# A change to a kernel

A Trainium2 kernel in raw Bass. Each change is traced through the code before it is run; then its result is given, and at the end why.

## The inputs

From the reference program:

~~~python
kernel_name = 'mk_decoder_postln_d1_seqx_r4_95dfd9'
~~~

The reference program's inputs, by name, type and shape:

~~~text
x: float32 [16, 256, 512]
ctx_2048: float32 [16, 256, 512]
L0_attn_Wq: float32 [512, 512]
L0_attn_Wk: float32 [512, 512]
L0_attn_Wv: float32 [512, 512]
L0_attn_Wo: float32 [512, 512]
L0_attn_bo: float32 [512]
L0_attn_lq1: float32 [16]
L0_attn_lq2: float32 [16]
L0_attn_lk1: float32 [16]
L0_attn_lk2: float32 [16]
L0_xattn_decay: float32 [1, 16, 1]
L0_ffn_W_fc: float32 [2048, 512]
L0_ffn_W_proj: float32 [512, 2048]
~~~

## The kernel

This version passes the check below. Parts that the changes do not touch are left out, as marked.

~~~python
from contextlib import ExitStack
import concourse.bass as bass
from concourse import mybir
import numpy as np
F32 = mybir.dt.float32
F32R = mybir.dt.float32r
BF16 = mybir.dt.bfloat16
I32 = mybir.dt.int32
ALU = mybir.AluOpType
ACT = mybir.ActivationFunctionType
AX = mybir.AxisListType.X
P = 128
B, S, D = 16, 256, 512
T = B * S
SB = 512
NSB = T // SB
TT = SB // P
KC = D // P
H = 16
HD = D // H
QD = HD // 2
LANES = P // H
G = SB // LANES
HID = 2048
HC = HID // P
WGROUP = 64
FMAX = float(np.finfo(np.float32).max)
FEPS = float(np.finfo(np.float32).eps)
LN_EPS = 1e-5
LAM_INIT = 0.8 - 0.6 * float(np.exp(-0.3 * 12))
QSCALE = float(QD) ** -0.5
SCAN_SCALE = 2.0 ** -20
SCAN_CLAMP = 2.0 ** 59
SCAN_VAR_MAX = FMAX / D * SCAN_SCALE ** 2
RSQRT_MAGIC = 1597463007.0
RSQRT_STEPS = 10
def at(i, per, k):
    return i * per + k
def later(i):
    return not (isinstance(i, int) and i == 0)
def weight_rows(m, ap):
    return ap.rearrange("p (x s) -> p s x", s=2) if m < 2 else ap.rearrange("p (s x) -> p s x", s=2)
def program(nc, x_in, ctx_in, wq, wk, wv, wo, bo, lq1, lq2, lk1, lk2, decay, w_fc, w_proj, out):
    x_t = x_in.rearrange("b s d -> (b s) d").rearrange("(i t p) d -> i p t d", i=NSB, p=P)
    ctx_t = ctx_in.rearrange("b s d -> (b s) d").rearrange("(i t p) d -> i p t d", i=NSB, p=P)
    out_t = out.rearrange("b s d -> (b s) d").rearrange("(i t p) d -> i p t d", i=NSB, p=P)
    fc_t = w_fc.rearrange("(i r p) d -> i p r d", i=NSB, p=P)
    proj_t = w_proj.rearrange("(b p) (i n) -> i p b n", p=P, i=NSB)
    q_scr = nc.dram_tensor("q_scr", [NSB, D, SB], F32, kind="Internal").ap()
    k_scr = nc.dram_tensor("k_scr", [NSB, D, SB], F32, kind="Internal").ap()
    v_scr = nc.dram_tensor("v_scr", [NSB, D, SB], F32, kind="Internal").ap()
    d_scr = nc.dram_tensor("d_scr", [P, H * G], F32, kind="Internal").ap()
    o_scr = nc.dram_tensor("o_scr", [NSB, D, SB], F32, kind="Internal").ap()
    wo_scr = nc.dram_tensor("wo_scr", [2, P, KC, D], F32, kind="Internal").ap()
    w1_scr = nc.dram_tensor("w1_scr", [P, KC, HID], F32, kind="Internal").ap()
    w2_scr = nc.dram_tensor("w2_scr", [P, HC, D], F32, kind="Internal").ap()
    with ExitStack() as stack:
        def sem(name):
            return stack.enter_context(nc.semaphore(name))
# ... lines 60 to 63 left out
        def restart():
            for r in "xyzc":
                spot[r] = region[r]
        def sb(r, name, shape, dt):
            size = int(np.prod(shape[1:])) * (2 if dt == BF16 else 4)
            where = spot[r]
            spot[r] += (size + 31) // 32 * 32
            return nc.alloc_sbuf_tensor_at(name, shape, dt, offset=where)
# ... lines 72 to 76 left out
        lexp = sb("s", "lexp", [P, 2], F32)
        lam = sb("s", "lam", [P, 1], F32)
# ... lines 79 to 95 left out
        wh = sb("x", "wh", [P, 3, KC, D], F32R)
        wl = sb("x", "wl", [P, 3, KC, D], F32R)
# ... lines 98 to 100 left out
        f_sb = sb("x", "f_sb", [P, 3, SB], F32)
# ... lines 102 to 108 left out
        k2 = sb("c", "k2", [P, 2 * H, G], F32)
        v2 = sb("c", "v2", [P, HD, G], F32)
# ... lines 111 to 114 left out
        o_sb = sb("c", "o_sb", [P, HD, G], F32)
# ... lines 116 to 118 left out
        wo_st = sb("z", "wo_st", [P, 2, KC, D], F32R)
# ... lines 120 to 122 left out
        ot = sb("x", "ot", [P, KC, SB], F32)
# ... lines 124 to 142 left out
        ps_f = stack.enter_context(nc.psum_tensor("ps_f", [P, 2, 512], F32))
        ps_s = stack.enter_context(nc.psum_tensor("ps_s", [P, 4, 512], F32))
        ps_o = stack.enter_context(nc.psum_tensor("ps_o", [P, 512], F32))
        ps_t = stack.enter_context(nc.psum_tensor("ps_t", [P, 512], F32))
        id_set = sem("id_set")
        const_ok = sem("const_ok")
        lam_ld, lam_step, lam_exp = sem("lam_ld"), sem("lam_step"), sem("lam_exp")
        wraw_ld, wtr_ps, wtr_hi, wtr_lo, wo_wr = (sem(n) for n in ("wraw_ld", "wtr_ps", "wtr_hi", "wtr_lo", "wo_wr"))
# ... lines 151 to 156 left out
        f_wr = [sem(f"f_wr{n}") for n in range(3)]
        qbd_ld = sem("qbd_ld")
        k2_ld, v2_ld, dbd_ld = sem("k2_ld"), sem("v2_ld"), sem("dbd_ld")
        d_wr, o_wr = sem("d_wr"), sem("o_wr")
# ... lines 161 to 177 left out
        ot_ld, xb_ld, cx_ld = sem("ot_ld"), sem("xb_ld"), sem("cx_ld")
# ... lines 179 to 201 left out
        out_wr = sem("out_wr")
        O_STEPS = 2 + RSQRT_STEPS
        N_STEPS_LN = 2 + RSQRT_STEPS
        N_STEPS = 3 + RSQRT_STEPS
        M_STEPS = 1 + RSQRT_STEPS
        def weight_part(m, k, w, part):
            dst = w[:, m, k, :] if m < 3 else wo_st[:, part, k, :]
            return dst.rearrange("p (s x) -> p s x", s=2)
        def rsqrt(step, y, x, t1, t2):
            step(nc.vector.tensor_scalar(y.bitcast(I32), x.bitcast(I32), -0.5, RSQRT_MAGIC, ALU.mult, ALU.add))
            for _ in range(3):
                step(nc.vector.tensor_tensor(t1, y, y, ALU.mult))
                step(nc.vector.scalar_tensor_tensor(out=t2, in0=t1, scalar=-0.5, in1=x, op0=ALU.mult, op1=ALU.mult))
                step(nc.vector.scalar_tensor_tensor(out=y, in0=t2, scalar=1.5, in1=y, op0=ALU.add, op1=ALU.mult))
        CUTS_2 = [0, 5, 10, 15, 20, 29, 33, 37, 42, 46, 51, 55, 60, 64]
        CUTS_1 = [0, 0, 0, 7, 13, 20, 26, 33, 39, 46, 52, 58, 64]
        CUTS_M = [0, 5, 10, 16, 21, 26, 32, 37, 42, 48, 53, 58, 64]
        W_FIRST = (7, 8)
        W_SECOND = (1, 2)
        def mix_bank(c):
            return ps_s[:, 0, :] if c % 2 == 0 else ps_o[:]
        def x_bank(t):
            return ps_t[:] if t % 2 == 0 else ps_f[:, 0, :]
        def phase_a(eng, body):
            for i in range(3):
                body(i, i >= 2, i >= 1, False)
            with eng.Fori(3, NSB) as i:
                body(i, True, True, True)
        LAG = 3
        AT_CTX = [1, 2, 3, 4]
        AT_PROJ = [4, 5, 6, 7]
        AT_SCAN = [9, 10, 11, 12]
        def phase_b(eng, body):
            body(0, True, False)
            with eng.Fori(1, NSB - 1) as i:
                body(i, True, True)
            body(NSB - 1, False, True)
        block = stack.enter_context(nc.Block())
        @block.sync
        def _(sp):
            for m, w in enumerate((wq, wk, wv, wo)):
                sp.dma_start(w_raw[:, m, :, :], w.rearrange("(c p) d -> p c d", p=P)).then_inc(wraw_ld, 16)
            for n, l in enumerate((lq1, lk1, lq2, lk2)):
                sp.dma_start(lvec[:, n, :], l.rearrange("(a n) -> a n", a=1).to_broadcast([P, QD])).then_inc(lam_ld, 16)
            dec_v = decay.rearrange("a (k q) c -> q (a c) k", q=4)
            for q in range(4):
                sp.dma_start(dec[32 * q:32 * (q + 1), :], dec_v[q].to_broadcast([32, KC]),
                             allow_slow_non_contiguous=True).then_inc(dec_ld, 16)
            sp.dma_start(xa[:], x_t[0]).then_inc(xa_ld, 16)
            for part in range(2):
                sp.wait_ge(wtr_hi, 16)
                sp.wait_ge(wtr_lo, 16)
                sp.dma_start(wo_scr[part], wo_st[:, part, :, :].bitcast(F32)).then_inc(wo_wr, 16)
            def hold(*waits):
                for n, (signal, value) in enumerate(waits):
                    if n and not isinstance(value, int):
                        sp.sem_inc(passed, 1)
                    sp.wait_ge(signal, value)
            def f_written(i, chunks):
                return [(f_wr[n % 3], at(i, 64, 16 * (n // 3 + 1))) for n in chunks]
            def q_load(i, s):
                for t in range(LANES):
                    sp.dma_start(qbd[H * t:H * (t + 1), t, :, :],
                                 q_scr[i, s * 256:(s + 1) * 256, t * G:(t + 1) * G].rearrange("(a d) g -> d a g", d=QD)
                                 ).then_inc(qbd_ld, 16)
            def k2_load(i):
                for t in range(LANES):
                    sp.dma_start(k2[H * t:H * (t + 1), :, :],
                                 k_scr[i, :, t * G:(t + 1) * G].rearrange("(h d) g -> d h g", d=QD)
                                 ).then_inc(k2_ld, 16)
            def v2_load(i):
                hold(*([(av_ps, at(i, 4, 0))] if later(i) else []),
                     *f_written(i, (9, 10, 11)))
                for t in range(LANES):
                    sp.dma_start(v2[H * t:H * (t + 1), :, :],
                                 v_scr[i, :, t * G:(t + 1) * G].rearrange("(h e) g -> h e g", e=HD)
                                 ).then_inc(v2_ld, 16)
            def first_half_load(i):
                hold((s_ps, at(i, 4, 0)) if later(i) else (zeroed, 2), *f_written(i, (0, 1, 5, 6, 7)))
                q_load(i, 0)
                k2_load(i)
            def second_half_load(i):
                hold((s_ps, at(i, 4, 2)), *f_written(i, (2, 3)))
                q_load(i, 1)
            def diff_move(i):
                hold((s_diff, at(i, 2, 2)))
                sp.dma_start(d_scr, diff[:].rearrange("p h g -> p (h g)")).then_inc(d_wr, 16)
                hold((d_wr, at(i, 16, 16)))
                for t in range(LANES):
                    sp.dma_start(dbd[H * t:H * (t + 1), t, :, :],
                                 d_scr[H * t:H * (t + 1), :].rearrange("a (h g) -> h a g", g=G)
                                 ).then_inc(dbd_ld, 16)
            def o_write(i):
                hold((o_done, i + 1))
                for t in range(LANES):
                    sp.dma_start(o_scr[i, :, t * G:(t + 1) * G].rearrange("(a e) g -> a e g", e=HD),
                                 o_sb[H * t:H * (t + 1), :, :]).then_inc(o_wr, 16)
            def w2_write(i):
                for r in range(2):
                    hold((wt_ev, at(i, 4, r + 3)))
                    sp.dma_start(w2_scr[:, bass.ds(i * 2 + r, 1), :],
                                 w_st[:, r:r + 1, :]).then_inc(wt_wr[r], 16)
            def body(i, do_2, do_1, do_o, last=False):
                if do_2:
                    v2_load(i - 2)
                if not later(i):
                    sp.dma_start(w_in[:].rearrange("p (r d) -> p r d", d=D), fc_t[i]).then_inc(wt_ld, 16)
                if not last:
                    hold((xt_ps, at(i, 4, 4)))
                    sp.dma_start(xa[:], x_t[i + 1]).then_inc(xa_ld, 16)
                if do_1:
                    first_half_load(i - 1)
                if later(i):
                    hold((wt_ps, at(i, 4, 0)))
                    sp.dma_start(w_in[:].rearrange("p (r d) -> p r d", d=D), fc_t[i]).then_inc(wt_ld, 16)
                    w2_write(i - 1)
                if do_o:
                    o_write(i - 3)
                if do_2:
                    diff_move(i - 2)
                if do_1:
                    second_half_load(i - 1)
                hold((wt_ps, at(i, 4, 2)))
                sp.dma_start(w_in[:].rearrange("p (b n) -> p b n", b=4), proj_t[i]).then_inc(wt_ld, 16)
                for r in range(2):
                    hold((wt_ev, at(i, 4, r + 1)))
                    sp.dma_start(w1_scr[:, :, bass.ds(i * 256 + r * P, P)],
                                 w_st[:, r, :].rearrange("p (k h) -> p k h", k=KC)).then_inc(wt_wr[r], 16)
            for i in range(3):
                body(i, i >= 2, i >= 1, False)
            with sp.Fori(3, NSB - 1) as i:
                body(i, True, True, True)
            body(NSB - 1, True, True, True, last=True)
            w2_write(NSB - 1)
            hold((f_ps, at(NSB, 12, 0)), *f_written(NSB - 1, (9, 10, 11)), *((w, at(NSB, 32, 0)) for w in wt_wr),
                 (wo_wr, 32), (o_wr, 128))
            sp.dma_start(cx[:], ctx_t[0]).then_inc(cx_ld, 16)
            sp.dma_start(ot[:], o_scr[0].rearrange("(c p) t -> p c t", p=P)).then_inc(ot_ld, 16)
            sp.dma_start(woh[:].bitcast(F32), wo_scr[0]).then_inc(wo_ld, 16)
            sp.dma_start(wol[:].bitcast(F32), wo_scr[1]).then_inc(wo_ld, 16)
            sp.dma_start(bob[:], bo.rearrange("(a n) -> a n", a=1).to_broadcast([P, D])).then_inc(bo_ld, 16)
            sp.dma_start(xb[:], x_t[0]).then_inc(xb_ld, 16)
            v2_load(NSB - 2)
            o_write(NSB - 3)
            first_half_load(NSB - 1)
            diff_move(NSB - 2)
            def load_first(i):
                sp.dma_start(ot[:], o_scr[i].rearrange("(c p) t -> p c t", p=P)).then_inc(ot_ld, 16)
                sp.dma_start(cx[:], ctx_t[i]).then_inc(cx_ld, 16)
            second_half_load(NSB - 1)
            v2_load(NSB - 1)
            hold((s_ps, at(NSB, 4, 0)))
            sp.dma_start(w1[:].bitcast(F32), w1_scr).then_inc(w1_ld, 16)
            o_write(NSB - 2)
# ... lines 356 to 363 left out
            def body_b(i, prep, fin):
                if fin:
                    hold((o2_done, at(i, TT, 0)))
                    sp.dma_start(out_t[i - 1], res[:]).then_inc(out_wr, 16)
                if prep:
                    hold((ot_hi, i + 2), (ot_lo, i + 2), (cx_ps, at(i, TT, 2 * TT)))
                    load_first(i + 2)
                    hold((x2_done, at(i, TT, 2 * TT)))
                    sp.dma_start(xb[:], x_t[i + 2]).then_inc(xb_ld, 16)
# ... lines 373 to 381 left out
        def _(pe):
            pe.wait_ge(id_set, 2)
            pe.wait_ge(wraw_ld, 64)
            for n in range(16):
                if n >= 4:
                    pe.wait_ge(wtr_hi, n - 3)
                    pe.wait_ge(wtr_lo, n - 3)
                for c in range(KC):
                    last = nc.tensor.transpose(ps_s[:, n % 4, c * P:(c + 1) * P],
                                               w_raw[:, n // 4, c, (n % 4) * P:(n % 4 + 1) * P], ident[:])
                last.then_inc(wtr_ps, 1)
            pe.wait_ge(wtr_hi, 16)
            pe.wait_ge(wtr_lo, 16)
            def x_transpose(i, t):
                if t == 0:
# ... lines 397 to 405 left out
                for k in range(KC):
                    last = nc.tensor.transpose(x_bank(t)[:, k * P:(k + 1) * P], xa[:, t, k * P:(k + 1) * P], ident[:])
                last.then_inc(xt_ps, 1)
            def project(i, n, beside):
                if n >= 2 or later(i):
# ... lines 411 to 415 left out
                for k in range(KC):
# ... lines 417 to 420 left out
                    if k == KC - 1:
                        last.then_inc(f_ps, 1)
                    beside(k)
            def scores(i, c, first, end):
                if first == 0:
                    if c % 2 == 0:
                        pe.wait_ge(qbd_ld, at(i, 256, 128 * (c // 2 + 1)))
                    if c == 0:
                        pe.wait_ge(k2_ld, at(i, 128, 128))
                    if c >= 2 or later(i):
                        pe.wait_ge(s_y, at(i, 4, c - 1))
                    if c == 2 and later(i):
                        pe.wait_ge(av_cp, at(i - 1, 4, 3))
                        pe.wait_ge(av_sq, at(i - 1, 4, 3))
                bank = ps_s[:, 2 * (c % 2):2 * (c % 2) + 2, :].rearrange("p b (g h) -> p (b g) h", h=2 * H)
# ... lines 436 to 439 left out
                if end == G // 2:
                    last.then_inc(s_ps, 1)
            def mix(i, c, first, end):
                if first == 0:
                    if c == 0:
                        pe.wait_ge(dbd_ld, at(i, 128, 128))
                        pe.wait_ge(v2_ld, at(i, 128, 128))
                        if isinstance(i, int) and i == NSB - 2:
                            pe.wait_ge(y_done, TT)
                        if isinstance(i, int) and i == NSB - 1:
                            pe.wait_ge(xx_hi, TT)
                            pe.wait_ge(xx_lo, TT)
                        if isinstance(i, int) and i == NSB - 1:
# ... lines 453 to 463 left out
                if end == G // 4:
                    last.then_inc(av_ps, 1)
            def w_transpose(i, u, r):
                pe.wait_ge(wt_ev, at(i, 4, 2 * u + r))
# ... lines 468 to 472 left out
                for k in range(4):
# ... lines 474 to 477 left out
                    last = nc.tensor.transpose(ps_t[:, k * P:(k + 1) * P], src, ident[:])
                last.then_inc(wt_ps, 1)
            def woven_scores(i, half, first, end):
                for c in range(2):
                    a, b = max(first - 32 * c, 0), min(end - 32 * c, 32)
                    if a < b:
                        scores(i, 2 * half + c, a, b)
            def woven_mix(i, first, end):
                mix(i, first // 16, first % 16, (end - 1) % 16 + 1)
            def body(i, do_2, do_1, do_o):
                for t in range(TT):
                    if do_2:
                        woven_scores(i - 2, 1, CUTS_2[t], CUTS_2[t + 1])
                    x_transpose(i, t)
                if do_2:
                    woven_scores(i - 2, 1, CUTS_2[TT], CUTS_2[TT + 1])
                for n in range(12):
                    def beside(k):
                        if n <= 1 and do_2:
                            part = TT + 1 + 4 * n + k
                            woven_scores(i - 2, 1, CUTS_2[part], CUTS_2[part + 1])
                        if 6 <= n <= 8 and do_1:
                            part = 4 * (n - 6) + k
                            woven_scores(i - 1, 0, CUTS_1[part], CUTS_1[part + 1])
                        if n >= 9 and do_2:
                            part = 4 * (n - 9) + k
                            woven_mix(i - 2, CUTS_M[part], CUTS_M[part + 1])
                    project(i, n, beside)
                    if n in W_FIRST:
                        w_transpose(i, 0, W_FIRST.index(n))
                    if n in W_SECOND and later(i):
                        w_transpose(i - 1, 1, W_SECOND.index(n))
# ... lines 510 to 512 left out
            def ctx_transpose(i, t):
                if t == 0:
                    pe.wait_ge(cx_ld, at(i, 16, 16))
                    if not later(i):
                        pe.wait_ge(wt_ev, at(NSB, 4, 0))
                    elif not (isinstance(i, int) and i == 1):
                        pe.wait_ge(m_step, at(i - 2, M_STEPS, 1))
                else:
                    pe.wait_ge(cx_sq, at(i, TT, t))
                for k in range(KC):
                    last = nc.tensor.transpose(ps_t[:, k * P:(k + 1) * P], cx[:, t, k * P:(k + 1) * P], ident[:])
                last.then_inc(cx_ps, 1)
# ... lines 525 to 541 left out
            def scan_transpose(i, t):
                if t == 0:
                    pe.wait_ge(cx_sq, at(i, TT, TT))
                    pe.wait_ge(scanned, at(i, 8, 8))
                else:
                    pe.wait_ge(z_done, at(i, TT, t))
                for k in range(KC):
                    last = nc.tensor.transpose(ps_t[:, k * P:(k + 1) * P], kv[:, k, t * P:(t + 1) * P], ident[:])
                last.then_inc(rs_ps, 1)
# ... lines 551 to 563 left out
            def up(i, j):
                if j == 0:
                    pe.wait_ge(xx_hi, at(i, TT, TT))
                    pe.wait_ge(xx_lo, at(i, TT, TT))
                if j >= 2 or later(i):
                    pe.wait_ge(r_done, at(i, HC, j - 1))
                for k in range(KC):
                    for xx in (x2h, x2l):
                        last = nc.tensor.matmul(ps_f[:, j % 2, :], w1[:, k, j * P:(j + 1) * P], xx[:, k, :],
                                                start=(k == 0 and xx is x2h), stop=(k == KC - 1 and xx is x2l))
                last.then_inc(f1_ps, 1)
            def down(i, j):
                pe.wait_ge(hh_done, at(i, HC, j + 1))
                pe.wait_ge(hl_done, at(i, HC, j + 1))
                if j == 0 and later(i):
                    pe.wait_ge(f2_ev, at(i, TT, 0))
                for t in range(TT):
                    for a in (hh, hl):
                        last = nc.tensor.matmul(ps_s[:, t, :], a[:, j % 4, t * P:(t + 1) * P], w2[:, j, :],
                                                start=(j == 0 and a is hh), stop=(j == HC - 1 and a is hl))
                last.then_inc(f2_ps, 1)
            def mean_square(i):
                if not later(i):
                    pe.wait_ge(const_ok, 1)
                pe.wait_ge(ha_done, at(i, HC - 1, HC - 1))
                if isinstance(i, int) and i == NSB - 1:
                    pe.wait_ge(m_step, at(i, M_STEPS, 0))
                for t in range(TT):
                    last = nc.tensor.matmul(ps_t[:, t:t + 1], h_acc[:, t * P:(t + 1) * P], ones[:],
                                            start=True, stop=True)
                last.then_inc(ms_ps, 1)
# ... lines 595 to 637 left out
        def _(act):
            act.wait_ge(lam_step, 2)
            nc.scalar.activation(lexp[:], lsum[:], ACT.Exp).then_inc(lam_exp, 1)
            for n in range(16):
                act.wait_ge(wtr_ps, n + 1)
                m, k = n // 4, n % 4
                nc.scalar.activation(weight_part(m, k, wh, 0), weight_rows(m, ps_s[:, k, :]), ACT.Copy,
                                     scale=QSCALE if m == 0 else 1.0).then_inc(wtr_hi, 1)
            def x_upper(i, t):
                act.wait_ge(xt_ps, at(i, TT, t + 1))
                if t == 0 and later(i):
                    act.wait_ge(f_ps, at(i, 12, 0))
                nc.scalar.activation(xth[:, :, t * P:(t + 1) * P], x_bank(t).rearrange("p (k t) -> p k t", k=KC),
                                     ACT.Copy).then_inc(xt_hi, 1)
            def f_copy(i, n):
                act.wait_ge(f_ps, at(i, 12, n + 1))
                if n >= 3 or later(i):
                    act.wait_ge(f_wr[n % 3], at(i, 64, 16 * (n // 3)))
                nc.scalar.activation(f_sb[:, n % 3, :], ps_f[:, n % 2, :], ACT.Copy).then_inc(f_ev, 1)
                act.wait_ge(f_ev, at(i, 12, n + 1))
                act.dma_start((q_scr, k_scr, v_scr)[n // 4][i, (n % 4) * P:(n % 4 + 1) * P, :],
                              f_sb[:, n % 3, :]).then_inc(f_wr[n % 3], 16)
            def exps(i, c):
                act.wait_ge(s_sub, at(i, 4, c + 1))
                nc.scalar.activation(sc[:, c % 2, :, :], sc[:, c % 2, :, :], ACT.Exp).then_inc(s_exp, 1)
            def mixed(i, c):
                act.wait_ge(av_ps, at(i, 4, c + 1))
                if c == 0 and later(i):
                    act.wait_ge(o_wr, at(i, 128, 0))
                nc.scalar.activation(o_sb[:, :, c * 16:(c + 1) * 16], mix_bank(c).rearrange("p (g e) -> p e g", e=HD),
                                     ACT.Copy).then_inc(av_cp, 1)
                if c >= 2:
                    act.wait_ge(o_red, at(i, 4, c - 1))
                nc.scalar.activation(o_sq[:, c % 2, :], mix_bank(c), ACT.Square).then_inc(av_sq, 1)
            def w_round(i, u):
                act.wait_ge(wt_ld, at(i, 32, 16 * (u + 1)))
                if u == 1:
                    act.wait_ge(wt_pn, at(i, 2, 1))
                elif later(i):
                    act.wait_ge(wt_pn, at(i, 2, 0))
                nc.scalar.activation(w_b[:], w_in[:], ACT.Copy).then_inc(wt_b, 1)
            def w_copy(i, u, r):
                act.wait_ge(wt_ps, at(i, 4, 2 * u + r + 1))
                if u == 1 or later(i):
                    act.wait_ge(wt_wr[r], at(i, 32, 16 * u))
                nc.scalar.activation(w_st[:, r, :], ps_t[:], ACT.Copy).then_inc(wt_ev, 1)
            def body(i, do_2, do_1, do_o):
                for t in range(TT):
                    x_upper(i, t)
                if do_2:
                    exps(i - 2, 2)
                for n in range(12):
                    if do_2 and n >= 9:
                        mixed(i - 2, n - 9)
                    f_copy(i, n)
                    if do_2 and n == 2:
                        exps(i - 2, 3)
                    if n in W_FIRST:
                        w_copy(i, 0, W_FIRST.index(n))
                    if do_1 and n == 6:
                        exps(i - 1, 0)
                    if n == 4:
                        w_round(i, 0)
                    if n == 10:
                        w_round(i, 1)
                    if do_1 and n == 8:
                        exps(i - 1, 1)
                    if n in W_SECOND and later(i):
                        w_copy(i - 1, 1, W_SECOND.index(n))
                if do_2:
                    mixed(i - 2, 3)
            phase_a(act, body)
            for r in range(2):
                w_copy(NSB - 1, 1, r)
            def out_upper(i):
                act.wait_ge(ot_ld, at(i, 16, 16))
                if later(i):
                    act.wait_ge(op_ps, at(i, TT, 0))
                nc.scalar.activation(oth[:], ot[:], ACT.Copy).then_inc(ot_hi, 1)
            def ctx_square(i, t):
                act.wait_ge(cx_ps, at(i, TT, t + 1))
                if t == 0 and later(i):
                    act.wait_ge(rs_ps, at(i, TT, 0))
                nc.scalar.activation(kv[:, :, t * P:(t + 1) * P], ps_t[:].rearrange("p (k t) -> p k t", k=KC),
                                     ACT.Square).then_inc(cx_sq, 1)
            def x2_upper(i, t):
                act.wait_ge(xx_ps, at(i, TT, t + 1))
                if t == 0 and later(i):
                    act.wait_ge(f1_ps, at(i, HC, 0))
                nc.scalar.activation(x2h[:, :, t * P:(t + 1) * P],
                                     (ps_t, ps_o)[t % 2][:].rearrange("p (k t) -> p k t", k=KC),
                                     ACT.Copy).then_inc(xx_hi, 1)
            def hidden(i, j):
                act.wait_ge(f1_ps, at(i, HC, j + 1))
# ... lines 732 to 741 left out
                if j >= 4 or later(i):
                    act.wait_ge(f2_ps, at(i, HC, j - 3))
                nc.scalar.activation(hh[:, j % 4, :], h_sb[:, j % 4, :], ACT.Copy).then_inc(hh_done, 1)
            for c in (2, 3):
                exps(NSB - 2, c)
# ... lines 747 to 759 left out
            def body_b(i, prep, fin):
                for j in range(HC):
# ... lines 762 to 769 left out
                            ctx_square(i + 1, AT_CTX.index(j))
                    if j == 6:
                        act.wait_ge(x2_done, at(i, TT, TT))
                        if fin:
                            act.wait_ge(o1_done, at(i, TT, 0))
                        else:
                            act.wait_ge(o_wr, at(NSB, 128, 0))
                        nc.scalar.activation(x2c[:], x2n[:], ACT.Copy).then_inc(x2_cp, 1)
                if prep:
                    x2_upper(i + 1, 2)
                    x2_upper(i + 1, 3)
                act.wait_ge(f2_ps, at(i, HC, HC))
                if fin:
                    act.wait_ge(out_wr, 16 * i)
                for t in range(TT):
                    nc.scalar.activation(res[:, t, :], ps_s[:, t, :], ACT.Copy).then_inc(f2_ev, 1)
            phase_b(act, body_b)
        @block.vector
        def _(v):
            v.wait_ge(lam_ld, 64)
            lv = lvec[:].rearrange("p (a b) n -> p a b n", b=2)
            nc.vector.tensor_tensor(lprod[:], lv[:, :, 0, :], lv[:, :, 1, :], ALU.mult).then_inc(lam_step, 1)
            v.wait_ge(lam_step, 1)
            nc.vector.tensor_reduce(out=lsum[:], in_=lprod[:], op=ALU.add, axis=AX).then_inc(lam_step, 1)
            for n in range(16):
                v.wait_ge(wtr_ps, n + 1)
                v.wait_ge(wtr_hi, n + 1)
                m, k = n // 4, n % 4
                nc.vector.scalar_tensor_tensor(out=weight_part(m, k, wl, 1), in0=weight_rows(m, ps_s[:, k, :]),
                                               scalar=QSCALE if m == 0 else 1.0,
                                               in1=weight_part(m, k, wh, 0).bitcast(F32),
                                               op0=ALU.mult, op1=ALU.subtract).then_inc(wtr_lo, 1)
            v.wait_ge(lam_exp, 1)
            nc.vector.tensor_tensor(lam[:], lexp[:, 0:1], lexp[:, 1:2], ALU.subtract).then_inc(lam_step, 1)
            v.wait_ge(lam_step, 3)
            nc.vector.tensor_scalar(lam[:], lam[:], LAM_INIT, None, ALU.add).then_inc(lam_step, 1)
            v.wait_ge(lam_step, 4)
            def x_lower(i, t):
                v.wait_ge(xt_ps, at(i, TT, t + 1))
                v.wait_ge(xt_hi, at(i, TT, t + 1))
                cols = slice(t * P, (t + 1) * P)
                nc.vector.tensor_tensor(xtl[:, :, cols], x_bank(t).rearrange("p (k t) -> p k t", k=KC),
                                        xth[:, :, cols].bitcast(F32), ALU.subtract).then_inc(xt_lo, 1)
            def soft_first(i, c):
                y = sc[:, c % 2, :, :]
# ... lines 815 to 819 left out
                nc.vector.scalar_tensor_tensor(out=y, in0=bank, scalar=0.0, in1=y, op0=ALU.max,
                                               op1=ALU.add).then_inc(s_y, 1)
                v.wait_ge(s_y, at(i, 4, c + 1))
                nc.vector.tensor_reduce(out=mx, in_=y, op=ALU.max, axis=AX).then_inc(s_max, 1)
                v.wait_ge(s_max, at(i, 4, c + 1))
                nc.vector.tensor_scalar(mx, mx, FMAX, None, ALU.min).then_inc(s_cap, 1)
                v.wait_ge(s_cap, at(i, 4, c + 1))
                nc.vector.scalar_tensor_tensor(out=y, in0=y, scalar=FMAX,
                                               in1=mx.unsqueeze(2).to_broadcast([P, G // 2, 2 * H]),
                                               op0=ALU.min, op1=ALU.subtract).then_inc(s_sub, 1)
            def soft_second(i, c):
                s, gh = c // 2, c % 2
# ... lines 832 to 840 left out
                if s == 0:
                    nc.vector.tensor_tensor(p1[:, :, groups], kept, inv.unsqueeze(1).to_broadcast([P, H, G // 2]),
                                            ALU.mult).then_inc(s_lam, 1)
                    v.wait_ge(s_lam, at(i, 4, c + 1))
                    return
                nc.vector.tensor_scalar(inv, inv, lam[:], None, ALU.mult).then_inc(s_lam, 1)
                v.wait_ge(s_lam, at(i, 4, c + 1))
                nc.vector.tensor_tensor(p2[:], kept, inv.unsqueeze(1).to_broadcast([P, H, G // 2]),
                                        ALU.mult).then_inc(s_p2, 1)
                v.wait_ge(s_p2, at(i, 2, gh + 1))
                if gh == 0 and later(i):
# ... lines 852 to 854 left out
            def square_sum(i, c):
                v.wait_ge(av_sq, at(i, 4, c + 1))
                nc.vector.tensor_reduce(out=o_ms[:, c * 16:(c + 1) * 16],
                                        in_=o_sq[:, c % 2, :].rearrange("p (g e) -> p g e", e=HD), op=ALU.add,
                                        axis=AX).then_inc(o_red, 1)
            def rms_scale(i):
                n = [0]
                def step(ins):
                    n[0] += 1
                    ins.then_inc(o_step, 1)
                    v.wait_ge(o_step, at(i, O_STEPS, n[0]))
# ... lines 866 to 871 left out
                nc.vector.tensor_tensor(o_sb[:], o_sb[:], o_rs[:].unsqueeze(1).to_broadcast([P, HD, G]),
                                        ALU.mult).then_inc(o_done, 1)
            def w_signs(i, u):
                n = [0]
                def step(ins):
                    n[0] += 1
                    ins.then_inc(wt_step, 1)
                    v.wait_ge(wt_step, at(i, 8, 4 * u + n[0]))
                wb = w_b[:].rearrange("p (q w) -> p q w", w=WGROUP)
                thr = gthr[:].unsqueeze(2).to_broadcast([P, 2 * D // WGROUP, WGROUP])
                v.wait_ge(wt_b, at(i, 2, u + 1))
                if u == 1:
                    v.wait_ge(wt_qs, at(i, 2, 1))
                elif later(i):
                    v.wait_ge(wt_qs, at(i, 2, 0))
                step(nc.vector.tensor_reduce(out=gsum[:], in_=wb, op=ALU.add, axis=AX, apply_absolute_value=True))
                step(nc.vector.tensor_scalar(gscale[:], gsum[:], 1.0 / WGROUP, 1e-8, ALU.mult, ALU.max))
                step(nc.vector.tensor_scalar(gthr[:], gscale[:], 257.0 / 512.0, None, ALU.mult))
                step(nc.vector.tensor_tensor(w_pos[:].rearrange("p (q w) -> p q w", w=WGROUP), wb, thr, ALU.is_gt))
                nc.vector.scalar_tensor_tensor(out=w_neg[:].rearrange("p (q w) -> p q w", w=WGROUP), in0=wb,
                                               scalar=-1.0, in1=thr, op0=ALU.mult, op1=ALU.is_gt).then_inc(wt_pn, 1)
            def body(i, do_2, do_1, do_o):
                for t in range(TT):
                    x_lower(i, t)
                if do_2:
                    soft_first(i - 2, 2)
                if do_o:
                    rms_scale(i - 3)
                if do_2:
                    soft_first(i - 2, 3)
                    soft_second(i - 2, 2)
                    soft_second(i - 2, 3)
                w_signs(i, 0)
                if do_1:
                    soft_first(i - 1, 0)
                    soft_second(i - 1, 0)
                    soft_first(i - 1, 1)
                    soft_second(i - 1, 1)
                for c in range(4):
                    if do_2:
                        square_sum(i - 2, c)
                    if c == 1:
                        w_signs(i, 1)
            phase_a(v, body)
            def out_lower(i):
                v.wait_ge(ot_ld, at(i, 16, 16))
                v.wait_ge(ot_hi, i + 1)
                if later(i):
                    v.wait_ge(op_ps, at(i, TT, 0))
                nc.vector.tensor_tensor(otl[:], ot[:], oth[:].bitcast(F32), ALU.subtract).then_inc(ot_lo, 1)
            def add_projection(i, t):
                v.wait_ge(op_ps, at(i, TT, t + 1))
                v.wait_ge(xb_bias, at(i, TT, t + 1))
                nc.vector.tensor_tensor(xb[:, t, :], ps_o[:], xb[:, t, :], ALU.add).then_inc(y_done, 1)
                v.wait_ge(y_done, at(i, TT, t + 1))
                nc.vector.bn_stats(stats[:, t, :], xb[:, t, :]).then_inc(y_st, 1)
            def norm(i, sem_, per, first, ready, src, dst, done, eps=LN_EPS, scale=None, var_max=None):
                n = [first]
                def step(ins):
                    n[0] += 1
                    ins.then_inc(sem_, 1)
                    v.wait_ge(sem_, at(i, per, n[0]))
# ... lines 934 to 945 left out
                for t in range(TT):
                    nc.vector.tensor_scalar(dst[:, t, :], src[:, t, :], moments[:, t, 0:1], ln_rs[:, t:t + 1],
                                            ALU.subtract, ALU.mult).then_inc(done, 1)
            def scan(i, chunks):
                v.wait_ge(cx_sq, at(i, TT, TT))
                for k in chunks:
                    for b in range(SB // S):
                        piece = kv[:, k, b * S:(b + 1) * S]
                        nc.vector.tensor_tensor_scan(out=piece, data0=dec[:, k:k + 1].to_broadcast([P, S]),
                                                     data1=piece, initial=0.0, op0=ALU.mult,
                                                     op1=ALU.add).then_inc(scanned, 1)
            def add_scan(i, t):
                v.wait_ge(rs_ps, at(i, TT, t + 1))
                if t == 0:
                    v.wait_ge(x1_done, at(i, TT, TT))
                nc.vector.scalar_tensor_tensor(out=xb[:, t, :], in0=ps_t[:], scalar=1.0, in1=xb[:, t, :],
                                               op0=ALU.add, op1=ALU.mult).then_inc(z_done, 1)
                v.wait_ge(z_done, at(i, TT, t + 1))
                nc.vector.tensor_scalar(xb[:, t, :], xb[:, t, :], SCAN_CLAMP, -SCAN_CLAMP, ALU.min,
                                        ALU.max).then_inc(z_cap, 1)
                v.wait_ge(z_cap, at(i, TT, t + 1))
                nc.vector.bn_stats(stats[:, t, :], xb[:, t, :]).then_inc(z_st, 1)
            def x2_norm(i):
                if later(i):
                    v.wait_ge(x2_cp, i)
                norm(i, n_step, 2 * N_STEPS, N_STEPS, z_st, xb, x2n, x2_done, eps=LN_EPS * SCAN_SCALE ** 2,
                     var_max=SCAN_VAR_MAX)
            def x2_lower(i, t):
                v.wait_ge(xx_ps, at(i, TT, t + 1))
                v.wait_ge(xx_hi, at(i, TT, t + 1))
                cols = slice(t * P, (t + 1) * P)
                nc.vector.tensor_tensor(x2l[:, :, cols], (ps_t, ps_o)[t % 2][:].rearrange("p (k t) -> p k t", k=KC),
                                        x2h[:, :, cols].bitcast(F32), ALU.subtract).then_inc(xx_lo, 1)
            def hidden_lower(i, j):
                v.wait_ge(hh_done, at(i, HC, j + 1))
                v.wait_ge(h_done, at(i, HC, j + 1))
                if j >= 4 or later(i):
                    v.wait_ge(f2_ps, at(i, HC, j - 3))
                nc.vector.tensor_tensor(hl[:, j % 4, :], h_sb[:, j % 4, :], hh[:, j % 4, :].bitcast(F32),
                                        ALU.subtract).then_inc(hl_done, 1)
            def hidden_rms(i):
                n = [0]
                def step(ins):
                    n[0] += 1
                    ins.then_inc(m_step, 1)
                    v.wait_ge(m_step, at(i, M_STEPS, n[0]))
                v.wait_ge(ms_ps, i + 1)
                step(nc.vector.tensor_scalar(h_ms[:], ps_t[:, 0:TT], 1.0 / HID, FEPS, ALU.mult, ALU.add))
                rsqrt(step, h_rs[:], h_ms[:], nt1[:, 0:TT], nt2[:, 0:TT])
                assert n[0] == M_STEPS
            def add_hidden(i, t):
                if t == 0:
                    v.wait_ge(x2_cp, i + 1)
                v.wait_ge(f2_ev, at(i, TT, t + 1))
                nc.vector.scalar_tensor_tensor(out=res[:, t, :], in0=res[:, t, :], scalar=h_rs[:, t:t + 1],
                                               in1=x2c[:, t, :], op0=ALU.mult, op1=ALU.add).then_inc(o1_done, 1)
                v.wait_ge(o1_done, at(i, TT, t + 1))
                nc.vector.bn_stats(stats[:, t, :], res[:, t, :]).then_inc(o1_st, 1)
            def out_norm(i):
                norm(i, m2_step, N_STEPS_LN, 0, o1_st, res, res, o2_done)
            def x1_norm(i):
                norm(i, n_step, 2 * N_STEPS, 0, y_st, xb, xb, x1_done, scale=SCAN_SCALE)
# ... lines 1008 to 1081 left out
            def body(i, do_2, do_1, do_o):
                for u in range(2):
                    pool.wait_ge(wt_pn, at(i, 2, u + 1))
                    pool.wait_ge(wt_step, at(i, 8, 4 * (u + 1)))
                    nc.gpsimd.tensor_tensor(w_pos[:], w_pos[:], w_neg[:], ALU.subtract).then_inc(wt_q, 1)
                    pool.wait_ge(wt_q, at(i, 2, u + 1))
                    nc.gpsimd.tensor_tensor(w_in[:].rearrange("p (q w) -> p q w", w=WGROUP),
                                            w_pos[:].rearrange("p (q w) -> p q w", w=WGROUP),
                                            gscale[:].unsqueeze(2).to_broadcast([P, 2 * D // WGROUP, WGROUP]),
                                            ALU.mult).then_inc(wt_qs, 1)
            phase_a(pool, body)
            def add_bias(i, t):
                if t == 0:
                    pool.wait_ge(xb_ld, at(i, 16, 16))
                nc.gpsimd.tensor_tensor(xb[:, t, :], xb[:, t, :], bob[:], ALU.add).then_inc(xb_bias, 1)
# ... lines 1097 to 1117 left out
INPUTS = ["x", "ctx_2048", "L0_attn_Wq", "L0_attn_Wk", "L0_attn_Wv", "L0_attn_Wo", "L0_attn_bo", "L0_attn_lq1",
          "L0_attn_lq2", "L0_attn_lk1", "L0_attn_lk2", "L0_xattn_decay", "L0_ffn_W_fc", "L0_ffn_W_proj"]
def kernel(**inputs):
# ... lines 1121 to 1124 left out
    for name in INPUTS:
        a = np.ascontiguousarray(inputs[name])
        arrays[f"in_{name}"] = a
        args.append(nc.dram_tensor(f"in_{name}", a.shape, mybir.dt.from_np(a.dtype), kind="ExternalInput").ap())
    out = nc.dram_tensor("out_y", (B, S, D), F32, kind="ExternalOutput").ap()
# ... lines 1130 to 1133 left out
~~~

## The check

Each version is built for the chip and then run in the instruction-level simulator with its race detector on. The run must end, and the outputs must be finite and agree with the reference within bounds. A version can fail by a data race, a semaphore race, a deadlock, NaN or inf, wrong values, a read of memory that it has not written, or a refusal by the build. The simulator fills memory that was never written with NaN and refuses most reads of bytes that still belong to an earlier tile. The race detector takes semaphore waits and drains, with what follows from them, as order. Queue order serves between TensorE's matmuls and transposes, except in the row-tile case below; on another engine it does not order a compute instruction's write after an earlier compute instruction's read, whatever the distance. It also counts as data races, when nothing orders them, two engines on one PSUM bank and 32-partition quadrant, reads included; two matmuls from different row tiles of one tiling mode into one bank and quadrant; and two Pool instructions in which different Q7 cores both read or both write the same 16 partitions, the cores being counted from each operand's start partition. A wait on an engine's compute instruction covers its earlier compute instructions. Most reads of SBUF or PSUM bytes last written under another tensor's name are refused, padding included.

## Change 1, to the kernel above

~~~diff
--- before.py
+++ after.py
@@ -38,19 +38,25 @@
     return i * per + k
 def later(i):
     return not (isinstance(i, int) and i == 0)
-def weight_rows(m, ap):
-    return ap.rearrange("p (x s) -> p s x", s=2) if m < 2 else ap.rearrange("p (s x) -> p s x", s=2)
+def weight_columns(m, ap, stored):
+    if m >= 2:
+        return [ap]
+    if stored:
+        ap = ap.rearrange("p (s d a) -> p s d a" if m == 0 else "p (d s a) -> p s d a", s=2, d=QD)
+    else:
+        ap = ap.rearrange("p (a d s) -> p s d a", s=2, d=QD)
+    return [ap[:, s] for s in range(2)]
 def program(nc, x_in, ctx_in, wq, wk, wv, wo, bo, lq1, lq2, lk1, lk2, decay, w_fc, w_proj, out):
     x_t = x_in.rearrange("b s d -> (b s) d").rearrange("(i t p) d -> i p t d", i=NSB, p=P)
     ctx_t = ctx_in.rearrange("b s d -> (b s) d").rearrange("(i t p) d -> i p t d", i=NSB, p=P)
     out_t = out.rearrange("b s d -> (b s) d").rearrange("(i t p) d -> i p t d", i=NSB, p=P)
     fc_t = w_fc.rearrange("(i r p) d -> i p r d", i=NSB, p=P)
     proj_t = w_proj.rearrange("(b p) (i n) -> i p b n", p=P, i=NSB)
-    q_scr = nc.dram_tensor("q_scr", [NSB, D, SB], F32, kind="Internal").ap()
-    k_scr = nc.dram_tensor("k_scr", [NSB, D, SB], F32, kind="Internal").ap()
-    v_scr = nc.dram_tensor("v_scr", [NSB, D, SB], F32, kind="Internal").ap()
+    q_scr = nc.dram_tensor("q_scr", [NSB, LANES, D, G], F32, kind="Internal").ap()
+    k_scr = nc.dram_tensor("k_scr", [NSB, LANES, D, G], F32, kind="Internal").ap()
+    v_scr = nc.dram_tensor("v_scr", [NSB, LANES, D, G], F32, kind="Internal").ap()
     d_scr = nc.dram_tensor("d_scr", [P, H * G], F32, kind="Internal").ap()
-    o_scr = nc.dram_tensor("o_scr", [NSB, D, SB], F32, kind="Internal").ap()
+    o_scr = nc.dram_tensor("o_scr", [NSB, LANES, D, G], F32, kind="Internal").ap()
     wo_scr = nc.dram_tensor("wo_scr", [2, P, KC, D], F32, kind="Internal").ap()
     w1_scr = nc.dram_tensor("w1_scr", [P, KC, HID], F32, kind="Internal").ap()
     w2_scr = nc.dram_tensor("w2_scr", [P, HC, D], F32, kind="Internal").ap()
@@ -205,8 +211,7 @@
         N_STEPS = 3 + RSQRT_STEPS
         M_STEPS = 1 + RSQRT_STEPS
         def weight_part(m, k, w, part):
-            dst = w[:, m, k, :] if m < 3 else wo_st[:, part, k, :]
-            return dst.rearrange("p (s x) -> p s x", s=2)
+            return w[:, m, k, :] if m < 3 else wo_st[:, part, k, :]
         def rsqrt(step, y, x, t1, t2):
             step(nc.vector.tensor_scalar(y.bitcast(I32), x.bitcast(I32), -0.5, RSQRT_MAGIC, ALU.mult, ALU.add))
             for _ in range(3):
@@ -262,24 +267,18 @@
             def q_load(i, s):
                 for t in range(LANES):
                     sp.dma_start(qbd[H * t:H * (t + 1), t, :, :],
-                                 q_scr[i, s * 256:(s + 1) * 256, t * G:(t + 1) * G].rearrange("(a d) g -> d a g", d=QD)
+                                 q_scr[i, t, s * 256:(s + 1) * 256, :].rearrange("(d a) g -> d a g", a=H)
                                  ).then_inc(qbd_ld, 16)
             def k2_load(i):
-                for t in range(LANES):
-                    sp.dma_start(k2[H * t:H * (t + 1), :, :],
-                                 k_scr[i, :, t * G:(t + 1) * G].rearrange("(h d) g -> d h g", d=QD)
-                                 ).then_inc(k2_ld, 16)
+                sp.dma_start(k2[:], k_scr[i].rearrange("t (d h) g -> (t d) h g", h=2 * H)).then_inc(k2_ld, 16)
             def v2_load(i):
                 hold(*([(av_ps, at(i, 4, 0))] if later(i) else []),
                      *f_written(i, (9, 10, 11)))
-                for t in range(LANES):
-                    sp.dma_start(v2[H * t:H * (t + 1), :, :],
-                                 v_scr[i, :, t * G:(t + 1) * G].rearrange("(h e) g -> h e g", e=HD)
-                                 ).then_inc(v2_ld, 16)
+                sp.dma_start(v2[:], v_scr[i].rearrange("t (h e) g -> (t h) e g", e=HD)).then_inc(v2_ld, 16)
             def first_half_load(i):
                 hold((s_ps, at(i, 4, 0)) if later(i) else (zeroed, 2), *f_written(i, (0, 1, 5, 6, 7)))
+                k2_load(i)
                 q_load(i, 0)
-                k2_load(i)
             def second_half_load(i):
                 hold((s_ps, at(i, 4, 2)), *f_written(i, (2, 3)))
                 q_load(i, 1)
@@ -293,9 +292,7 @@
                                  ).then_inc(dbd_ld, 16)
             def o_write(i):
                 hold((o_done, i + 1))
-                for t in range(LANES):
-                    sp.dma_start(o_scr[i, :, t * G:(t + 1) * G].rearrange("(a e) g -> a e g", e=HD),
-                                 o_sb[H * t:H * (t + 1), :, :]).then_inc(o_wr, 16)
+                sp.dma_start(o_scr[i].rearrange("t (a e) g -> (t a) e g", e=HD), o_sb[:]).then_inc(o_wr, 16)
             def w2_write(i):
                 for r in range(2):
                     hold((wt_ev, at(i, 4, r + 3)))
@@ -333,10 +330,14 @@
                 body(i, True, True, True)
             body(NSB - 1, True, True, True, last=True)
             w2_write(NSB - 1)
+            def ot_load(i):
+                for c in range(KC):
+                    sp.dma_start(ot[:, c, :].rearrange("p (t g) -> p t g", g=G),
+                                 o_scr[i, :, c * P:(c + 1) * P, :].rearrange("t p g -> p t g")).then_inc(ot_ld, 16)
             hold((f_ps, at(NSB, 12, 0)), *f_written(NSB - 1, (9, 10, 11)), *((w, at(NSB, 32, 0)) for w in wt_wr),
-                 (wo_wr, 32), (o_wr, 128))
+                 (wo_wr, 32), (o_wr, 16))
             sp.dma_start(cx[:], ctx_t[0]).then_inc(cx_ld, 16)
-            sp.dma_start(ot[:], o_scr[0].rearrange("(c p) t -> p c t", p=P)).then_inc(ot_ld, 16)
+            ot_load(0)
             sp.dma_start(woh[:].bitcast(F32), wo_scr[0]).then_inc(wo_ld, 16)
             sp.dma_start(wol[:].bitcast(F32), wo_scr[1]).then_inc(wo_ld, 16)
             sp.dma_start(bob[:], bo.rearrange("(a n) -> a n", a=1).to_broadcast([P, D])).then_inc(bo_ld, 16)
@@ -346,7 +347,7 @@
             first_half_load(NSB - 1)
             diff_move(NSB - 2)
             def load_first(i):
-                sp.dma_start(ot[:], o_scr[i].rearrange("(c p) t -> p c t", p=P)).then_inc(ot_ld, 16)
+                ot_load(i)
                 sp.dma_start(cx[:], ctx_t[i]).then_inc(cx_ld, 16)
             second_half_load(NSB - 1)
             v2_load(NSB - 1)
@@ -426,7 +427,7 @@
                     if c % 2 == 0:
                         pe.wait_ge(qbd_ld, at(i, 256, 128 * (c // 2 + 1)))
                     if c == 0:
-                        pe.wait_ge(k2_ld, at(i, 128, 128))
+                        pe.wait_ge(k2_ld, at(i, 16, 16))
                     if c >= 2 or later(i):
                         pe.wait_ge(s_y, at(i, 4, c - 1))
                     if c == 2 and later(i):
@@ -443,7 +444,7 @@
                 if first == 0:
                     if c == 0:
                         pe.wait_ge(dbd_ld, at(i, 128, 128))
-                        pe.wait_ge(v2_ld, at(i, 128, 128))
+                        pe.wait_ge(v2_ld, at(i, 16, 16))
                         if isinstance(i, int) and i == NSB - 2:
                             pe.wait_ge(y_done, TT)
                         if isinstance(i, int) and i == NSB - 1:
@@ -641,8 +642,10 @@
             for n in range(16):
                 act.wait_ge(wtr_ps, n + 1)
                 m, k = n // 4, n % 4
-                nc.scalar.activation(weight_part(m, k, wh, 0), weight_rows(m, ps_s[:, k, :]), ACT.Copy,
-                                     scale=QSCALE if m == 0 else 1.0).then_inc(wtr_hi, 1)
+                for high, raw in zip(weight_columns(m, weight_part(m, k, wh, 0), True),
+                                     weight_columns(m, ps_s[:, k, :], False)):
+                    last = nc.scalar.activation(high, raw, ACT.Copy, scale=QSCALE if m == 0 else 1.0)
+                last.then_inc(wtr_hi, 1)
             def x_upper(i, t):
                 act.wait_ge(xt_ps, at(i, TT, t + 1))
                 if t == 0 and later(i):
@@ -655,15 +658,16 @@
                     act.wait_ge(f_wr[n % 3], at(i, 64, 16 * (n // 3)))
                 nc.scalar.activation(f_sb[:, n % 3, :], ps_f[:, n % 2, :], ACT.Copy).then_inc(f_ev, 1)
                 act.wait_ge(f_ev, at(i, 12, n + 1))
-                act.dma_start((q_scr, k_scr, v_scr)[n // 4][i, (n % 4) * P:(n % 4 + 1) * P, :],
-                              f_sb[:, n % 3, :]).then_inc(f_wr[n % 3], 16)
+                act.dma_start((q_scr, k_scr, v_scr)[n // 4][i, :, (n % 4) * P:(n % 4 + 1) * P, :]
+                              .rearrange("t f g -> f t g"),
+                              f_sb[:, n % 3, :].rearrange("p (t g) -> p t g", g=G)).then_inc(f_wr[n % 3], 16)
             def exps(i, c):
                 act.wait_ge(s_sub, at(i, 4, c + 1))
                 nc.scalar.activation(sc[:, c % 2, :, :], sc[:, c % 2, :, :], ACT.Exp).then_inc(s_exp, 1)
             def mixed(i, c):
                 act.wait_ge(av_ps, at(i, 4, c + 1))
                 if c == 0 and later(i):
-                    act.wait_ge(o_wr, at(i, 128, 0))
+                    act.wait_ge(o_wr, at(i, 16, 0))
                 nc.scalar.activation(o_sb[:, :, c * 16:(c + 1) * 16], mix_bank(c).rearrange("p (g e) -> p e g", e=HD),
                                      ACT.Copy).then_inc(av_cp, 1)
                 if c >= 2:
@@ -710,7 +714,7 @@
             for r in range(2):
                 w_copy(NSB - 1, 1, r)
             def out_upper(i):
-                act.wait_ge(ot_ld, at(i, 16, 16))
+                act.wait_ge(ot_ld, at(i, 64, 64))
                 if later(i):
                     act.wait_ge(op_ps, at(i, TT, 0))
                 nc.scalar.activation(oth[:], ot[:], ACT.Copy).then_inc(ot_hi, 1)
@@ -773,7 +777,7 @@
                         if fin:
                             act.wait_ge(o1_done, at(i, TT, 0))
                         else:
-                            act.wait_ge(o_wr, at(NSB, 128, 0))
+                            act.wait_ge(o_wr, at(NSB, 16, 0))
                         nc.scalar.activation(x2c[:], x2n[:], ACT.Copy).then_inc(x2_cp, 1)
                 if prep:
                     x2_upper(i + 1, 2)
@@ -795,15 +799,12 @@
                 v.wait_ge(wtr_ps, n + 1)
                 v.wait_ge(wtr_hi, n + 1)
                 m, k = n // 4, n % 4
-                nc.vector.scalar_tensor_tensor(out=weight_part(m, k, wl, 1), in0=weight_rows(m, ps_s[:, k, :]),
-                                               scalar=QSCALE if m == 0 else 1.0,
-                                               in1=weight_part(m, k, wh, 0).bitcast(F32),
-                                               op0=ALU.mult, op1=ALU.subtract).then_inc(wtr_lo, 1)
-            v.wait_ge(lam_exp, 1)
-            nc.vector.tensor_tensor(lam[:], lexp[:, 0:1], lexp[:, 1:2], ALU.subtract).then_inc(lam_step, 1)
-            v.wait_ge(lam_step, 3)
-            nc.vector.tensor_scalar(lam[:], lam[:], LAM_INIT, None, ALU.add).then_inc(lam_step, 1)
-            v.wait_ge(lam_step, 4)
+                for low, high, raw in zip(weight_columns(m, weight_part(m, k, wl, 1), True),
+                                          weight_columns(m, weight_part(m, k, wh, 0), True),
+                                          weight_columns(m, ps_s[:, k, :], False)):
+                    last = nc.vector.scalar_tensor_tensor(out=low, in0=raw, scalar=QSCALE if m == 0 else 1.0,
+                                                          in1=high.bitcast(F32), op0=ALU.mult, op1=ALU.subtract)
+                last.then_inc(wtr_lo, 1)
             def x_lower(i, t):
                 v.wait_ge(xt_ps, at(i, TT, t + 1))
                 v.wait_ge(xt_hi, at(i, TT, t + 1))
@@ -914,7 +915,7 @@
                         w_signs(i, 1)
             phase_a(v, body)
             def out_lower(i):
-                v.wait_ge(ot_ld, at(i, 16, 16))
+                v.wait_ge(ot_ld, at(i, 64, 64))
                 v.wait_ge(ot_hi, i + 1)
                 if later(i):
                     v.wait_ge(op_ps, at(i, TT, 0))
~~~

### Trace

1. Hunks in the diff's order.
 - `weight_rows` becomes `weight_columns`, a list of column views. The scratches `q_scr`, `k_scr`, `v_scr` and `o_scr` become [8, 8, 512, 64].
 - `weight_part` loses its split.
 - `q_load`, `k2_load`, `v2_load` and `o_write` take new patterns. The last three become one DMA each, 16 on the semaphore instead of 128. `first_half_load` swaps its two loads.
 - `ot_load` is new: four DMAs, 64 on `ot_ld`; `(o_wr, 128)` becomes `(o_wr, 16)`.
 - The PE waits on `k2_ld` and `v2_ld` go to 16 per trip.
 - The ACT weight split, `f_copy`'s DMA, and the `o_wr` and `ot_ld` waits change.
 - The DVE weight split changes, and five lines after it go: the wait on `lam_exp`, the subtract and the add into `lam`, and two waits on `lam_step`.
 - `out_lower` waits for 64.

2. Column order of q. Raw columns are (a d s), viewed as [s, d, a], 16 x 16 per s; stored are (s d a), so f = 256s + 16d + a. `q_load` reads rows 256s to 256s+255 as "(d a) g -> d a g" with a=16. Partition d, then a, then g: the same element as the old "(a d)" form gave. Chunks 0 and 1 still hold s=0, chunks 2 and 3 s=1, so `f_written(i, (0, 1, 5, 6, 7))` and `(2, 3)` still name the right q chunks.

3. Column order of k. Stored (d s a): f = 32d + 16s + a. `k2_load` reads "t (d h) g -> (t d) h g" with h=32, so h = 16s + a, as before. The merge (t d) needs stride t = 16 x stride d: 512*64 = 32768 and 16 * 32*64 = 32768. All four k chunks, 4 to 7, are needed. Chunk 4 is on `f_wr[1]` with value 32 and chunk 7 on `f_wr[1]` with 48, so waiting for 7 covers 4.

4. v and o. "t (h e) g -> (t h) e g": stride h is 32*64 = 2048, times 16 is 32768, which merges. Partition 16t+h matches the old `v2[H * t:H * (t + 1)]`. `o_write` mirrors it with `o_sb` [128, 32, 64]. The store of `f_copy` sends [128, 8, 64] into "t f g -> f t g"; both sides have three dims of equal sizes.

5. Does a count of 16 let a wait be met by the wrong DMA? For `k2_ld`, trip 0 waits 16, trip 1 waits 32, the last, i=7, waits 128. The next load follows `hold((s_ps, at(i, 4, 0))`, reached only after the earlier scores, which waited for the earlier load. For `v2_ld` the hold on `av_ps` does the same. For `o_wr`, `mixed` waits `at(i, 16, 0)` before it overwrites `o_sb`, and the next `o_write` follows `o_done`; so write 1 is issued after write 0 has landed in full. `(o_wr, 16)` then means write 0.

6. `ot_ld`: four DMAs of 16 per load, and both readers wait `at(i, 64, 64)`: 64, 128, up to 512. Only the total of all four is waited for, so no part count is trusted; the Trainium skill's DMA page states that only the full increment means all data has landed. A reload in `body_b` follows `ot_hi` and `ot_lo` of the earlier contents. The start-up lines 356 to 363 are left out, so any `o_wr` count there cannot be read.

7. Weight split on ACT and DVE. For m < 2 there are two activations, the increment on the second; a wait on an engine's compute instruction covers its earlier compute instructions, so `wtr_hi` covers both. Their outputs are disjoint halves: s=0 and s=1 columns. On DVE, in0 is in PSUM and in1 in SBUF, at most one PSUM tensor input, all from partition 0. DVE still waits for `wtr_hi` n+1, so the two engines are not on one `ps_s` bank together. For m >= 2 the views are whole and the old path is kept.

8. Are the removed five lines made up elsewhere? Before, DVE did `nc.vector.tensor_tensor(lam[:], lexp[:, 0:1], lexp[:, 1:2], ALU.subtract)` and `nc.vector.tensor_scalar(lam[:], lam[:], LAM_INIT, None, ALU.add)`. These are the only printed writers of `lam`. No hunk adds a writer, and the unseen lines are unchanged from a version in which those two filled it. What remains is `lprod`, `lsum` with `lam_step` reaching 2, and ACT's `lexp`, raising `lam_exp` to 1, which no printed line now waits for. Nothing stalls on it: ACT's own `act.wait_ge(lam_step, 2)` is still met, and no printed wait asks for 3 or 4.

9. Who reads `lam`? `soft_second`, for s = 1: `nc.vector.tensor_scalar(inv, inv, lam[:], None, ALU.mult).then_inc(s_lam, 1)`. For trips 0 and 1, c is 0 or 1, so s = 0 and the function returns before that line. At trip 2 of phase A, `body(2, True, True, False)` calls `soft_second(0, 2)`: s = 1, and `lam` is read. `lam` is its own [P, 1] tensor, `sb("s", "lam", [P, 1], F32)`, in region "s", and `restart()` resets only x, y, z and c, so no printed allocation overlays it. Its 128 words are therefore never written when this read comes.

10. Could anything stop the run sooner? Before trip 2 only the weight split, projections, first-half loads and scores run; steps 2 to 7 found no unmatched count or unordered pair there. If the simulator let the read through, NaN would pass into `inv`, `p2` and the mix. The read of unwritten bytes comes before that NaN spreads.

11. Weighing: the layout rewrite holds together in column order, merges and counts. The fault is the lost computation of `lam`, whose read at `soft_second(0, 2)` occurs on every schedule. The forecast is a failure by a read of memory never written, with NaN as its consequence if not refused at once.

Verdict before the run: it reads memory that it has not written, or goes out of bounds (chance of passing: 3 in 100).

### Result

The version read memory that it had not written, or went out of bounds.

~~~text
RuntimeError: Attempt to read data for sbuf tensor lam_55 (id: 12) accessed memory that's uninitialized
~~~

## Trying a fix

Steps 8 and 9 found this fault: the message's `lam_55` is the [P, 1] tensor `lam`, read uninitialized by `soft_second` for s = 1 once its two writers were deleted. The repair restores those writers and their waits after the weight loop, where `lexp` is ready and before any reader.

~~~diff
--- before.py
+++ after.py
@@ -806,4 +806,9 @@
                                                           in1=high.bitcast(F32), op0=ALU.mult, op1=ALU.subtract)
                 last.then_inc(wtr_lo, 1)
+            v.wait_ge(lam_exp, 1)
+            nc.vector.tensor_tensor(lam[:], lexp[:, 0:1], lexp[:, 1:2], ALU.subtract).then_inc(lam_step, 1)
+            v.wait_ge(lam_step, 3)
+            nc.vector.tensor_scalar(lam[:], lam[:], LAM_INIT, None, ALU.add).then_inc(lam_step, 1)
+            v.wait_ge(lam_step, 4)
             def x_lower(i, t):
                 v.wait_ge(xt_ps, at(i, TT, t + 1))
~~~

The five lines fill `lam` before phase A and wait for its completion, so the read in `soft_second` finds written bytes. They add no new count: `lam_exp` reaches 1 and `lam_step` reaches 4 as before. What remains is a second fault in the new layout that the early stop hid, such as an `o_wr` or `ot_ld` count in the left-out start-up lines, or a DMA pattern of phase B. The printed counts agree, so a pass is likelier. Chance of passing: 85 in 100.

The patched version passed the check.

The pass confirms that restoring the five lines cures the fault, and that the rest of the rewrite, the `o_wr` and `ot_ld` counts included, satisfies this check; the patched version was not run on a chip. Nothing of the layout change is given up, and the waits are those that the code had before. No run tested the last of them, `v.wait_ge(lam_step, 4)`, alone.

## Why change 1 failed

The rule that decides is the check's: most reads of memory that the version has not written are refused, DVE's read of `lam` in `soft_second` among them. Before the change, DVE's subtract and add filled `lam` ahead of phase A, behind `v.wait_ge(lam_exp, 1)` and `v.wait_ge(lam_step, 3)`.

A chip would be harmed too (not run): by the code, the second softmax half would be scaled by whatever bytes lay in `lam`, and wrong values would follow.

The trace in hindsight. The forecast before the run was right. Step 8 decided it by listing what the removed lines wrote, and step 9 found the first read at `soft_second(0, 2)`. Step 10's "only" is false: before that read `second_half_load(0)`, `soft_second(0, 0)`, `soft_second(0, 1)` and `w_signs` run too, though the forecast does not rest on that list. Step 9 is loose on trip 0: with `do_1` and `do_2` both false there, `soft_second` is not called at all, and of trips 0 and 1 only trip 1 calls it, with c of 0 and 1. The counts recompute: `k2_ld` and `v2_ld` reach 128 at i=7, `ot_ld` 512 after eight loads, and 512*64 = 32768 = 16 * 32*64 for the merged strides.

The patched version keeps the whole layout rewrite, which settles the doubts of steps 2 to 7 for the checker, the unseen `o_wr` count of step 6 among them; it settles nothing about the chip. Step 8's "only printed writers" left the omitted lines open, and the message closes that: no writer there had filled it before the read.

To carry over. When a hunk that rewrites a loop also deletes the lines after it, list each tensor those lines wrote and look for its remaining writers and readers. A missing writer can leave every wait satisfied, as here, so the semaphore counts alone do not show it.
